# A change to a kernel

A Trainium2 kernel in Tile for eight cores. Each change is traced through the code before it is run; then its result is given, and at the end why.

## The inputs

From the reference program:

~~~python
kernel_name = 'mk_seq_preln_d1_jaxref_r8_30cbd6'
_drawn_inputs = setup_float32
def setup_float32(seed: int=0):
    np.random.seed(seed)
    _w = jnp.asarray
    def _L0_attn_setup():
        import jax, jax.numpy as jnp
        import numpy as np
        DIM = 128
        B, N = (8, 512)
        EPS = 1e-06
        key = jax.random.key(0)
        k1, k2, k3, k4 = jax.random.split(key, 4)
        x = jax.random.normal(k1, (B, N, DIM), dtype=jnp.float32)
        s = 1.0 / np.sqrt(DIM)
        W_qkv = jax.random.uniform(k2, (3 * DIM, DIM), jnp.float32, -s, s)
        W_out = jax.random.uniform(k3, (DIM, DIM), jnp.float32, -s, s)
        b_out = jax.random.uniform(k4, (DIM,), jnp.float32, -s, s)
        return {'x': x, 'W_qkv': W_qkv, 'W_out': W_out, 'b_out': b_out}
    _L0_attn_in = _L0_attn_setup()
    def _L0_ffn_setup():
        import math
        import jax, jax.numpy as jnp
        from jax import lax
        import numpy as np
        E = 16
        K = 2
        CF = 1.25
        key = jax.random.key(0)
        k0, k1, k2, k3, k4 = jax.random.split(key, 5)
        B, S, D, H = (2, 256, 128, 128)
        scale = 0.02
        return {'x': jax.random.normal(k0, (B, S, D), dtype=jnp.float32), 'router_w': jax.random.normal(k1, (D, E), dtype=jnp.float32) * scale, 'gate_w': jax.random.normal(k2, (E, D, H), dtype=jnp.float32) * scale, 'up_w': jax.random.normal(k3, (E, D, H), dtype=jnp.float32) * scale, 'down_w': jax.random.normal(k4, (E, H, D), dtype=jnp.float32) * scale}
    _L0_ffn_in = _L0_ffn_setup()
    _d = {'L0_attn_x': _L0_attn_in['x'], 'L0_attn_W_qkv': _L0_attn_in['W_qkv'], 'L0_attn_W_out': _L0_attn_in['W_out'], 'L0_attn_b_out': _L0_attn_in['b_out'], 'L0_ffn_router_w': _L0_ffn_in['router_w'], 'L0_ffn_gate_w': _L0_ffn_in['gate_w'], 'L0_ffn_up_w': _L0_ffn_in['up_w'], 'L0_ffn_down_w': _L0_ffn_in['down_w']}
    _x0 = _d['L0_attn_x']
    _d['L0_attn_x'] = jax.random.normal(jax.random.fold_in(jax.random.key(0), 1), (16, 256, 128), dtype=_x0.dtype)
    del _x0
    return _d
def setup_float32(seed=0):
    import zlib
    import numpy as np
    out = dict(_drawn_inputs(seed))
    spreads = {}
    factors = {'L0_ffn_router_w': 8.0, 'L0_ffn_gate_w': 8.0, 'L0_ffn_up_w': 8.0, 'L0_ffn_down_w': 8.0}
    for name, (base, spread) in spreads.items():
        noise = np.random.default_rng([zlib.crc32(name.encode()), seed]).standard_normal(out[name].shape)
        drawn = base * np.exp(spread * noise) if base else spread * noise
        out[name] = jnp.asarray(drawn.astype(out[name].dtype))
    for name, factor in factors.items():
        out[name] = (out[name] * factor).astype(out[name].dtype)
    return out
def setup_inputs():
    return {k: jnp.asarray(v).astype(jnp.bfloat16) for k, v in setup_float32(0).items()}
~~~

## The kernel

This version passes the check below.

~~~python
import itertools
import struct
import concourse.bass as bass
import concourse.tile as tile
from concourse import mybir
from concourse.libnrt import CoreAddress, get_dma_mask_from_physical
from concourse.replica_groups import logical_to_physical_core_id
F32 = mybir.dt.float32
BF16 = mybir.dt.bfloat16
AF = mybir.ActivationFunctionType
OP = mybir.AluOpType
AX = mybir.AxisListType
ET = mybir.EngineType
D = 128
E = 16
CAP = 640.0
OUT = 2
EPS_HI = struct.unpack("<f", struct.pack("<I", struct.unpack("<I", struct.pack("<f", 1e-6))[0] & 0xFFFF0000))[0]
ALL = ("core_a", "core_b", "hbm")
def input_shard_spec():
    return {"L0_attn_x": (ALL, None, None)}
def kernel(tc: tile.TileContext, ins: dict, outs: list) -> None:
    nc = tc.nc
    x_d = ins["L0_attn_x"]
    wqkv_d = ins["L0_attn_W_qkv"]
    wout_d = ins["L0_attn_W_out"]
    bout_d = ins["L0_attn_b_out"]
    rw_d = ins["L0_ffn_router_w"]
    gw_d = ins["L0_ffn_gate_w"]
    uw_d = ins["L0_ffn_up_w"]
    dw_d = ins["L0_ffn_down_w"]
    out = outs[0]
    V, S, G, T = nc.vector, nc.scalar, nc.gpsimd, nc.tensor
    with (
        tc.sbuf_pool(name="const", bufs=1) as cp,
        tc.sbuf_pool(name="work", bufs=1) as wp,
        tc.sbuf_pool(name="moe", bufs=3) as mp,
        tc.psum_pool(name="psR", bufs=1) as pr_,
        tc.psum_pool(name="psA", bufs=1, reuse_waits="tile") as pa,
        tc.manual_schedule(engines={ET.PE, ET.Activation, ET.DVE, ET.Pool, ET.SP}),
    ):
        x_sb = wp.tile([128, 2, 2, D], BF16, name="x_sb")
        nc.sync.dma_start(
            out=x_sb[:].rearrange("p b j d -> p b (j d)"),
            in_=x_d[:, :, :].rearrange("b (p j) d -> p b (j d)", j=2),
        )
        wout = cp.tile([128, D], BF16, name="wout")
        S.dma_start(out=wout[:], in_=wout_d[:, :])
        wqkv = cp.tile([128, 3, D], BF16, name="wqkv")
        nc.sync.dma_start(out=wqkv[:], in_=wqkv_d[:, :].rearrange("(c e) d -> e c d", c=3))
        bout = cp.tile([128, D], BF16, name="bout")
        nc.sync.dma_start(out=bout[:], in_=bout_d[:].partition_broadcast(128))
        rw = cp.tile([128, E], BF16, name="rw")
        nc.sync.dma_start(out=rw[:], in_=rw_d[:, :])
        gw = cp.tile([128, E, D], BF16, name="gw")
        uw = cp.tile([128, E, D], BF16, name="uw")
        dw = cp.tile([128, E, D], BF16, name="dw")
        for h in range(2):
            s = slice(8 * h, 8 * h + 8)
            nc.sync.dma_start(out=gw[:, s, :], in_=gw_d[s, :, :].rearrange("e d h -> d e h"))
            nc.sync.dma_start(out=uw[:, s, :], in_=uw_d[s, :, :].rearrange("e d h -> d e h"))
        nc.sync.dma_start(out=dw[:], in_=dw_d[:, :, :].rearrange("e d h -> d e h"))
        S.preload_act_table(AF.Sqrt)
        idb = cp.tile([128, 128], BF16, name="idb")
        eps1 = cp.tile([128, 1], F32, name="eps1")
        ones = cp.tile([128, 128], BF16, name="ones")
        mean_w = cp.tile([128, 128], BF16, name="mean_w")
        tri = cp.tile([128, 2, 128], BF16, name="tri")
        sel = cp.tile([8, 8], BF16, name="sel")
        vo = wp.tile([128, 4, 130], BF16, name="vo")
        V.memset(eps1[:], 1e-5)
        onef = cp.tile([1, 128], F32, name="onef")
        V.memset(onef[:], 1.0)
        eps6 = cp.tile([1, 2], BF16, name="eps6")
        V.memset(eps6[:, 0:1], EPS_HI)
        V.memset(eps6[:, 1:2], 1e-6 - EPS_HI)
        V.memset(ones[:], 1.0)
        V.memset(tri[:], 1.0)
        V.memset(mean_w[:], 1.0 / D)
        V.memset(sel[:], 1.0)
        V.memset(vo[:, :, 128:129], 1.0)
        G.affine_select(
            out=idb[:], in_=ones[:], pattern=[[1, 128]], base=0, channel_multiplier=-1,
            compare_op=OP.is_equal, fill=0.0,
        )
        x4 = x_sb[:].rearrange("p b j d -> p (b j) d")
        def bank(tag, shape, dt, name):
            return pa.tile(shape, dt, name=name, tag=tag)
        warm = pa.tile([128, 128], F32, name="warm", tag="W")
        def spin(n):
            for _ in range(n):
                T.matmul(warm[:], lhsT=ones[:], rhs=ones[:], start=True, stop=True)
        spin(24)
        def ln_sqrt(mv, rs, b):
            S.activation(out=rs[:, 2 * b:2 * b + 2, :], in_=mv[:, :, 1:2], func=AF.Sqrt, bias=eps1[:])
        def ln_apply(mv, rs, src, dst, b):
            V.reciprocal(out=rs[:, 2 * b:2 * b + 2, :], in_=rs[:, 2 * b:2 * b + 2, :])
            for j in range(2):
                t = 2 * b + j
                V.tensor_scalar(
                    out=dst[:, t, :], in0=src[:, t, :], scalar1=mv[:, j, 0:1], scalar2=rs[:, t, :],
                    op0=OP.subtract, op1=OP.mult,
                )
        B2 = range(2)
        rs1 = wp.tile([128, 4, 1], F32, name="rs1")
        xn = wp.tile([128, 4, D], BF16, name="xn")
        xnT = wp.tile([128, 4, 128], BF16, name="xnT")
        k_sb = wp.tile([128, 4, 128], BF16, name="k_sb")
        qT = wp.tile([128, 512], BF16, name="qT")
        kvw = wp.tile([128, 2, 130], BF16, name="kvw")
        wT_ps = pr_.tile([128, 3, 128], BF16, name="wT_ps", tag="rA")
        wT = cp.tile([128, 4, 128], BF16, name="wT")
        wvo_ps = pa.tile([128, 128], F32, name="wvo_ps", tag="V0")
        def bn(src, st, b):
            for j in range(2):
                V.bn_stats(out=st[:, j, :], in_=src[:, 2 * b + j, :])
        def aggr(st, mv):
            for j in range(2):
                V.bn_aggr(out=mv[:, j, :], in_=st[:, j, :])
        st1 = [wp.tile([128, 2, 6], F32, name=f"st1{b}") for b in B2]
        mv1 = [wp.tile([128, 2, 2], F32, name=f"mv1{b}") for b in B2]
        bn(x4, st1[0], 0)
        aggr(st1[0], mv1[0])
        bn(x4, st1[1], 1)
        T.transpose(wT_ps[:, 2, :], wout[:], idb[:])
        T.transpose(wT_ps[:, 0, :], wqkv[:, 0, :], idb[:])
        T.transpose(wT_ps[:, 1, :], wqkv[:, 1, :], idb[:])
        spin(4)
        ln_sqrt(mv1[0], rs1, 0)
        S.copy(out=wT[:, 3, :], in_=wT_ps[:, 2, :])
        S.copy(out=wT[:, 0:2, :], in_=wT_ps[:, 0:2, :])
        ln_apply(mv1[0], rs1, x4, xn, 0)
        aggr(st1[1], mv1[1])
        T.matmul(wvo_ps[:], lhsT=wqkv[:, 2, :], rhs=wT[:, 3, :], start=True, stop=True)
        ln_sqrt(mv1[1], rs1, 1)
        idf = cp.tile([128, 128], F32, name="idf")
        G.tensor_copy(out=idf[:], in_=idb[:])
        rwf = cp.tile([128, E], F32, name="rwf")
        G.tensor_copy(out=rwf[:], in_=rw[:])
        xb = wp.tile([128, 4, D], F32, name="xb")
        for b in B2:
            G.tensor_tensor(
                out=xb[:, 2 * b:2 * b + 2, :], in0=x4[:, 2 * b:2 * b + 2, :],
                in1=bout[:].unsqueeze(1).broadcast_to([128, 2, D]), op=OP.add,
            )
        for i in range(2):
            G.affine_select(
                out=tri[:, i, :], in_=tri[:, i, :], pattern=[[1, 128]], base=0, channel_multiplier=-1,
                compare_op=OP.is_gt if i == 0 else OP.is_ge, fill=0.0,
            )
        strict, incl = tri[:, 0, :], tri[:, 1, :]
        pid = nc.sync.partition_id()
        G.affine_select(
            out=sel[:], in_=sel[:], pattern=[[1, 8]], base=0, channel_multiplier=-1, compare_op=OP.is_gt, fill=0.0
        )
        selc = cp.tile([8, 1], BF16, name="selc")
        nc.sync.dma_start(out=selc[:], in_=sel[:, bass.ds(pid, 1)])
        pert = cp.tile([1, 4, E], F32, name="pert")
        G.iota(pert[:], pattern=[[0, 4], [1, E]], base=0, channel_multiplier=0, allow_small_or_imprecise_dtypes=True)
        G.tensor_scalar(out=pert[:], in0=pert[:], scalar1=-2.0e-6, scalar2=0.0, op0=OP.mult, op1=OP.add)
        every = [wp.tile([128, 8, 2, D], BF16, name=f"every{b}") for b in B2]
        cm_ps = pr_.tile([128, E], F32, name="cm_ps", tag="rA")
        rwc = cp.tile([128, E], F32, name="rwc")
        v_ps, num_ps, xnT_ps = [], [], []
        def xn_transpose(b):
            xnT_ps.append(bank(f"X{b}", [128, 2, 128], BF16, f"xnT_ps{b}"))
            for j in range(2):
                T.transpose(xnT_ps[b][:, j, :], xn[:, 2 * b + j, :], idb[:])
        k_ps, q_ps = [], []
        def keys(b):
            k_ps.append(bank(f"V{b}", [128, 2, 128], F32, f"k_ps{b}"))
            for j in range(2):
                T.matmul(k_ps[b][:, j, :], lhsT=xnT[:, 2 * b + j, :], rhs=wT[:, 1, :], start=True, stop=True)
        def relu_k(b):
            V.tensor_scalar(
                out=k_sb[:, 2 * b:2 * b + 2, :], in0=k_ps[b][:], scalar1=0.0, scalar2=1e-6, op0=OP.max, op1=OP.add
            )
        def values(b):
            v_ps.append(bank(f"X{b}", [128, 2, 128], F32, f"v_ps{b}"))
            for j in range(2):
                T.matmul(v_ps[b][:, j, :], lhsT=xnT[:, 2 * b + j, :], rhs=wT[:, 2, :], start=True, stop=True)
        def queries(b):
            q_ps.append(bank(f"Q{b}", [128, 256], F32, f"q_ps{b}"))
            T.matmul(
                q_ps[b][:], lhsT=wT[:, 0, :], rhs=xnT[:, 2 * b:2 * b + 2, :].rearrange("p t c -> p (t c)"),
                start=True, stop=True,
            )
        def v_evac(b):
            S.copy(out=vo[:, 2 * b:2 * b + 2, 0:128], in_=v_ps[b][:])
        def key_value(b):
            kvw_ps = bank(f"V{b}", [128, 129], F32, f"kvw_ps{b}")
            for j in range(2):
                T.matmul(kvw_ps[:], lhsT=k_sb[:, 2 * b + j, :], rhs=vo[:, 2 * b + j, 0:129], start=(j == 0), stop=(j == 1))
            S.copy(out=kvw[:, b, 0:129], in_=kvw_ps[:])
        def den_eps(b):
            n = bank(f"Q{b}", [128, 2, 256], F32, f"num_ps{b}")
            num_ps.append(n)
            for j in range(2):
                for i in range(2):
                    T.matmul(
                        n[:, j, 128:129], lhsT=ones[0:1, :], rhs=eps6[:, i:i + 1],
                        start=(i == 0 and j == 0), stop=False, skip_group_check=True,
                    )
        def numerator(b):
            for j in range(2):
                t = 2 * b + j
                T.matmul(
                    num_ps[b][:, j, 0:129], lhsT=qT[:, 128 * t:128 * t + 128], rhs=kvw[:, b, 0:129],
                    start=False, stop=True, skip_group_check=True,
                )
        xn_transpose(0)
        S.copy(out=wT[:, 2, :], in_=wvo_ps[:])
        V.tensor_copy(out=xnT[:, 0:2, :], in_=xnT_ps[0][:])
        ln_apply(mv1[1], rs1, x4, xn, 1)
        spin(3)
        T.matmul(cm_ps[:], lhsT=mean_w[:], rhs=rw[:], start=True, stop=True)
        keys(0)
        relu_k(0)
        values(0)
        queries(0)
        V.tensor_scalar(out=qT[:, 0:256], in0=q_ps[0][:], scalar1=0.0, scalar2=1e-6, op0=OP.max, op1=OP.add)
        V.tensor_tensor(out=rwc[:], in0=rwf[:], in1=cm_ps[:], op=OP.subtract)
        xn_transpose(1)
        v_evac(0)
        S.copy(out=xnT[:, 2:4, :], in_=xnT_ps[1][:])
        spin(2)
        key_value(0)
        den_eps(0)
        queries(1)
        keys(1)
        numerator(0)
        values(1)
        S.activation(out=qT[:, 256:512], in_=q_ps[1][:], func=AF.Relu)
        G.tensor_scalar(out=qT[:, 256:512], in0=qT[:, 256:512], scalar1=1e-6, scalar2=None, op0=OP.add)
        x1 = wp.tile([128, 4, D], F32, name="x1")
        z = wp.tile([128, 4, 1], F32, name="z")
        rs2 = wp.tile([128, 4, 1], F32, name="rs2")
        xn2 = wp.tile([128, 4, D], BF16, name="xn2")
        xTf = wp.tile([128, 4, 128], F32, name="xTf")
        xTb = wp.tile([128, 512], BF16, name="xTb")
        lgc = pr_.tile([128, 8, E], F32, name="lgc", tag="rA")
        lg, cnt_ps = lgc[:, 0:4, :], lgc[0:1, 4:8, :].rearrange("p (b k) e -> p b (k e)", b=2)
        def recip_den(b):
            s = slice(2 * b, 2 * b + 2)
            V.reciprocal(out=z[:, s, :], in_=num_ps[b][:, :, 128:129])
        def x1_transpose(b):
            ps = bank(f"X{b}", [128, 2, 128], F32, f"x1T{b}")
            for j in range(2):
                T.transpose(ps[:, j, :], x1[:, 2 * b + j, :], idf[:])
            return ps
        def logits(b):
            for t in (2 * b, 2 * b + 1):
                T.matmul(
                    lgc[:, t, :], lhsT=xTf[:, t, :], rhs=rwc[:], start=False, stop=True, skip_group_check=True
                )
        def xn2_transpose(b):
            xT = bank(f"Q{b}", [128, 2, 128], BF16, f"xT{b}")
            for j in range(2):
                T.transpose(xT[:, j, :], xn2[:, 2 * b + j, :], idb[:])
            return xT
        def residual1(t):
            V.scalar_tensor_tensor(
                out=x1[:, t, :], in0=num_ps[t // 2][:, t % 2, 0:128], scalar=z[:, t, :], in1=xb[:, t, :],
                op0=OP.mult, op1=OP.add,
            )
        T.matmul(
            lg, lhsT=onef[:], rhs=pert[:].rearrange("p t e -> p (t e)"), start=True, stop=False, skip_group_check=True
        )
        recip_den(0)
        relu_k(1)
        v_evac(1)
        key_value(1)
        den_eps(1)
        spin(4)
        numerator(1)
        residual1(0)
        residual1(1)
        st2 = [wp.tile([128, 2, 6], F32, name=f"st2{b}") for b in B2]
        mv2 = [wp.tile([128, 2, 2], F32, name=f"mv2{b}") for b in B2]
        bn(x1, st2[0], 0)
        aggr(st2[0], mv2[0])
        recip_den(1)
        ps0 = x1_transpose(0)
        ln_sqrt(mv2[0], rs2, 0)
        residual1(2)
        V.reciprocal(out=rs2[:, 0:2, :], in_=rs2[:, 0:2, :])
        residual1(3)
        bn(x1, st2[1], 1)
        aggr(st2[1], mv2[1])
        S.copy(out=xTf[:, 0:2, :], in_=ps0[:])
        spin(10)
        for t, tag in ((2, "X1"), (3, "V1")):
            ps1 = bank(tag, [128, 128], F32, f"x1T{t}")
            T.transpose(ps1[:], x1[:, t, :], idf[:])
            S.copy(out=xTf[:, t, :], in_=ps1[:])
        G.tensor_scalar(
            out=xn2[:, 0, :], in0=x1[:, 0, :], scalar1=mv2[0][:, 0, 0:1], scalar2=rs2[:, 0, :],
            op0=OP.subtract, op1=OP.mult,
        )
        GP, UP, SG, US = {}, {}, {}, {}
        gbanks, ubanks = itertools.cycle(("V0", "W", "Q0")), itertools.cycle(("X0", "V1", "X1", "Q1"))
        def project(ps, w, e, b):
            c = slice(0, 512) if b is None else slice(256 * b, 256 * b + 256)
            T.matmul(ps[:, c], lhsT=w[:, e, :], rhs=xTb[:, c], start=True, stop=True, skip_group_check=True)
        def gate(e, b=None):
            if e not in GP:
                GP[e] = bank(next(gbanks), [128, 512], F32, f"g_ps{e}")
            project(GP[e], gw, e, b)
        def up(e, b=None):
            if e not in UP:
                UP[e] = bank(next(ubanks), [128, 512], F32, f"u_ps{e}")
            project(UP[e], uw, e, b)
        logits(0)
        ln_sqrt(mv2[1], rs2, 1)
        V.tensor_scalar(
            out=xn2[:, 1, :], in0=x1[:, 1, :], scalar1=mv2[0][:, 1, 0:1], scalar2=rs2[:, 1, :],
            op0=OP.subtract, op1=OP.mult,
        )
        xT0 = xn2_transpose(0)
        logits(1)
        S.copy(out=xTb[:, 0:256], in_=xT0[:].rearrange("p t c -> p (t c)"))
        S.preload_act_table_set("silu_and_others")
        gate(0, 0)
        up(0, 0)
        ln_apply(mv2[1], rs2, x1, xn2, 1)
        xT1 = xn2_transpose(1)
        gate(1, 0), up(1, 0)
        gate(2, 0), up(2, 0)
        m8 = wp.tile([128, 4, 8], F32, name="m8")
        for t in range(4):
            V.max(out=m8[:, t, :], in_=lgc[:, t, :])
        V.tensor_copy(out=xTb[:, 256:512], in_=xT1[:].rearrange("p t c -> p (t c)"))
        h_all = wp.tile([128, E, 512], BF16, name="h_all")
        hw = wp.tile([128, 4, E, 128], BF16, name="hw")
        WB = wp.tile([128, 4, E, 128], BF16, name="WB")
        def silu(e):
            SG[e] = mp.tile([128, 512], BF16, name="sg", bufs=6)
            S.activation(out=SG[e][:], in_=GP[e][:], func=AF.Silu)
        def evac(e):
            US[e] = mp.tile([128, 512], BF16, name="us", bufs=4)
            S.copy(out=US[e][:], in_=UP[e][:])
        def mul(eng, e):
            u = US[e] if e in US else UP[e]
            eng.tensor_tensor(out=h_all[:, e, :], in0=u[:], in1=SG[e][:], op=OP.mult)
        def weigh(eng, t, a, b):
            eng.tensor_tensor(
                out=hw[:, t, a:b, :], in0=h_all[:, a:b, 128 * t:128 * t + 128], in1=WB[:, t, a:b, :], op=OP.mult
            )
        oh = wp.tile([128, 4, 2, E], BF16, name="oh")
        oht = oh[:].rearrange("p t k e -> p t (k e)")
        dl = wp.tile([128, 4, E + 1], F32, name="dl")
        th = wp.tile([128, 4, E + 1], F32, name="th")
        om = wp.tile([128, 4, E + 1], F32, name="om")
        r = wp.tile([128, 4, E + 1], F32, name="r")
        w2 = wp.tile([128, 4, 1], F32, name="w2")
        zn = wp.tile([128, 4, 1], F32, name="zn")
        zs = wp.tile([128, 4, 1], F32, name="zs")
        xz = wp.tile([128, 2, D], BF16, name="xz")
        ohe = wp.tile([128, 4, 2, E], F32, name="ohe")
        wk = wp.tile([128, 4, 2, E], F32, name="wk")
        wmf = wp.tile([128, OUT], F32, name="wmf")
        sc = wp.tile([128, OUT, D], BF16, name="sc")
        wm = wp.tile([128, 8, 4, 2], BF16, name="wm")
        wr = wp.tile([8, 8, 128], BF16, name="wr")
        cntf = wp.tile([1, 2, 32], BF16, name="cntf")
        allc = wp.tile([8, 2, 32], BF16, name="allc")
        V.tensor_tensor(
            out=oh[:], in0=lg.unsqueeze(2).broadcast_to([128, 4, 2, E]),
            in1=m8[:, :, 0:2].unsqueeze(3).broadcast_to([128, 4, 2, E]), op=OP.is_equal,
        )
        V.tensor_tensor(out=dl[:, :, E:E + 1], in0=m8[:, :, 1:2], in1=m8[:, :, 0:1], op=OP.subtract)
        V.tensor_tensor(
            out=dl[:, :, 0:E], in0=lg, in1=m8[:, :, 0:1].broadcast_to([128, 4, E]), op=OP.subtract
        )
        V.tensor_tensor(out=dl[:], in0=dl[:], in1=rs2[:].broadcast_to([128, 4, E + 1]), op=OP.mult)
        gate(0, 1)
        silu(0)
        for b in B2:
            for j in range(2):
                T.matmul(
                    cnt_ps[:, b, :], lhsT=ones[:, 0:1], rhs=oht[:, 2 * b + j, :], start=False, stop=(j == 1),
                    skip_group_check=True,
                )
        V.tensor_copy(out=cntf[:], in_=cnt_ps)
        up(0, 1)
        S.activation(out=th[:], in_=dl[:], func=AF.Tanh, scale=0.5)
        gate(1, 1)
        silu(1)
        up(1, 1), gate(2, 1)
        silu(2)
        with tc.collective(replica_groups=[list(range(8))], shared_outs=[allc[:]], sems=1) as cc:
            (recv,) = cc.sems
            inc = cc.remote_dma_broadcast_einops(
                allc[:].rearrange("p b f -> p (b f)"), cntf[:].rearrange("p b f -> p (b f)"), remote_sem=recv,
                repeat="R p f -> S (R p) f",
            )
            cc.wait_inc(recv, inc, acquire=[allc[:]])
        G.tensor_scalar(out=om[:], in0=th[:], scalar1=-1.0, scalar2=1.0, op0=OP.mult, op1=OP.add)
        G.tensor_scalar(out=w2[:], in0=th[:, :, E:E + 1], scalar1=1.0, scalar2=None, op0=OP.add)
        G.tensor_tensor(out=ohe[:, :, 1, :], in0=oh[:, :, 1, :], in1=w2[:].broadcast_to([128, 4, E]), op=OP.mult)
        G.tensor_copy(out=ohe[:, :, 0, :], in_=oh[:, :, 0, :])
        mul(V, 0)
        V.reciprocal(out=r[:, :, E:E + 1], in_=om[:, :, E:E + 1])
        G.tensor_tensor(
            out=ohe[:, :, 1, :], in0=ohe[:, :, 1, :], in1=r[:, :, E:E + 1].broadcast_to([128, 4, E]), op=OP.mult
        )
        gate(3)
        silu(3)
        cum_ps = pr_.tile([128, 2, 2, 32], F32, name="cum_ps", tag="rA")
        ohv = oh[:].rearrange("p (b j) k e -> p b j (k e)", b=2)
        def acc(o, l, rhs, first=False, last=False):
            T.matmul(o, lhsT=l, rhs=rhs, start=first, stop=last, skip_group_check=True)
        acc(cum_ps[:], strict, ohv[:, :, 1:2, :].broadcast_to([128, 2, 2, 32]), first=True)
        acc(cum_ps[:, :, 0, :], strict, ohv[:, :, 0, :])
        acc(cum_ps[:, :, 1, :], incl, ohv[:, :, 0, :])
        for j in range(2):
            acc(cum_ps[:, 1, :, :], ones[:], ohv[:, 0, j:j + 1, :].broadcast_to([128, 2, 32]))
        for b in B2:
            acc(
                cum_ps[:].rearrange("p b j f -> p (b j) f"), selc[:].broadcast_to([8, 128]),
                allc[:, b:b + 1, :].broadcast_to([8, 4, 32]), last=(b == 1),
            )
        mul(V, 1)
        V.scalar_tensor_tensor(
            out=wk[:].rearrange("p t k e -> p t (k e)"), in0=cum_ps[:].rearrange("p b j f -> p (b j) f"), scalar=CAP,
            in1=ohe[:].rearrange("p t k e -> p t (k e)"), op0=OP.is_lt, op1=OP.mult,
        )
        V.tensor_tensor(
            out=wm[:].rearrange("p l t g -> p t g l"),
            in0=wk[:, :, 0, :].rearrange("p t (g l) -> p t g l", g=2),
            in1=wk[:, :, 1, :].rearrange("p t (g l) -> p t g l", g=2), op=OP.add,
        )
        G.tensor_tensor(out=wmf[:], in0=wk[:, 3, 0, 0:OUT], in1=wk[:, 3, 1, 0:OUT], op=OP.add)
        gate(4)
        silu(4)
        up(2, 1)
        mul(V, 2)
        up(3), gate(5)
        evac(3)
        mul(G, 3)
        silu(5)
        V.reciprocal(out=r[:, :, 0:E], in_=om[:, :, 0:E])
        wr_ps = pr_.tile([8, 8, 128], BF16, name="wr_ps", tag="rA")
        for l in range(8):
            T.transpose(wr_ps[:, l, :], wm[:, l, :, :].rearrange("p t g -> p (t g)"), idb[:])
        V.tensor_copy(out=wr[:], in_=wr_ps[:])
        for g in range(2):
            for t in range(4):
                row = 2 * t + g
                lo = OUT if (t, g) == (3, 0) else 0
                nc.sync.dma_start(
                    out=WB[:, t, 8 * g + lo:8 * g + 8, :].rearrange("p e c -> p (e c)"),
                    in_=wr[row:row + 1, lo:8, :].rearrange("o l c -> o (l c)").unsqueeze(1).broadcast_to(
                        [1, 128, 128 * (8 - lo)]
                    ),
                )
        up(5), up(4)
        evac(5)
        mul(G, 5)
        mul(V, 4)
        V.tensor_reduce(out=zn[:], in_=r[:, :, 0:E], axis=AX.X, op=OP.add)
        gate(6)
        silu(6)
        up(6)
        mul(V, 6)
        V.tensor_scalar(out=zn[:], in0=zn[:], scalar1=2.0, scalar2=-16.0, op0=OP.mult, op1=OP.add)
        G.tensor_tensor(out=xz[:], in0=x1[:, 0:2, :], in1=zn[:, 0:2, :].broadcast_to([128, 2, D]), op=OP.mult)
        gate(7)
        silu(7)
        up(7), gate(8)
        silu(8)
        mul(V, 7)
        up(8)
        V.reciprocal(out=zs[:], in_=zn[:])
        mul(V, 8)
        gate(9)
        silu(9)
        up(9), gate(10)
        silu(10)
        mul(V, 9)
        up(10), gate(11)
        silu(11)
        o_ps = [None] * 4
        def down(t, a, z, first=False, last=False):
            for e in range(a, z):
                T.matmul(
                    o_ps[t][:], lhsT=hw[:, t, e, :], rhs=dw[:, e, :], start=(first and e == a), stop=(last and e == z - 1),
                    skip_group_check=True,
                )
        def finish(t):
            S.mul(every[t // 2][:, 0, t % 2, :], o_ps[t][:], zs[:, t, :])
        def finish_add(t):
            V.scalar_tensor_tensor(
                out=every[t // 2][:, 0, t % 2, :], in0=o_ps[t][:], scalar=zs[:, t, :], in1=x1[:, t, :], op0=OP.mult, op1=OP.add
            )
        def residual_in(t):
            T.matmul(o_ps[t][:], lhsT=idb[:], rhs=xz[:, t, :], start=False, stop=False, skip_group_check=True)
        weigh(G, 0, 0, 5)
        mul(V, 10)
        weigh(V, 0, 5, 8)
        up(11), gate(12)
        evac(11)
        mul(G, 11)
        silu(12)
        weigh(V, 1, 0, 8)
        up(12), gate(13)
        silu(13)
        mul(V, 12)
        up(13), gate(14)
        evac(13)
        silu(14)
        o_ps[0] = pr_.tile([128, 128], F32, name="o_ps0", tag="rA")
        up(14), gate(15)
        SG[15] = mp.tile([128, 512], BF16, name="sg", bufs=6)
        US[15] = mp.tile([128, 512], BF16, name="us", bufs=4)
        mul(G, 13)
        weigh(G, 2, 0, 3)
        weigh(G, 3, 4, 8)
        weigh(G, 3, 8, 10)
        weigh(V, 2, 3, 8)
        mul(V, 14)
        up(15)
        for b in B2:
            c = slice(256 * b, 256 * b + 256)
            S.activation(out=SG[15][:, c], in_=GP[15][:, c], func=AF.Silu)
            S.copy(out=US[15][:, c], in_=UP[15][:, c])
        def mul_last(b):
            c = slice(256 * b, 256 * b + 256)
            V.tensor_tensor(out=h_all[:, 15, c], in0=US[15][:, c], in1=SG[15][:, c], op=OP.mult)
        for t in (1, 2):
            o_ps[t] = bank(next(gbanks), [128, 128], F32, f"o_ps{t}")
        o_ps[3] = bank(next(ubanks), [128, 128], F32, "o_ps3")
        out3 = bank(next(ubanks), [128, 4, 128], F32, "out3")
        def outputs(a, z):
            for e in range(a, z):
                T.matmul(
                    out3[:, e, :], lhsT=h_all[:, e, 384:512], rhs=dw[:, e, :], start=True, stop=True,
                    skip_group_check=True,
                )
        def weigh_outputs(a, z):
            for e in range(a, z):
                S.mul(sc[:, e, :], out3[:, e, :], wmf[:, e:e + 1])
        def add_outputs(a, z):
            for e in range(a, z):
                T.matmul(o_ps[3][:], lhsT=idb[:], rhs=sc[:, e, :], start=(e == 0), stop=False, skip_group_check=True)
        down(0, 0, 8, first=True)
        residual_in(0)
        down(1, 0, 8, first=True)
        residual_in(1)
        mul_last(0)
        down(2, 3, 8, first=True)
        outputs(0, OUT)
        weigh_outputs(0, OUT)
        weigh(V, 0, 8, 12)
        weigh(V, 0, 12, 16)
        down(0, 8, 12)
        down(0, 12, 16, last=True)
        finish(0)
        weigh(V, 1, 8, 12)
        weigh(V, 1, 12, 16)
        down(2, 0, 3)
        down(1, 8, 12)
        down(1, 12, 16, last=True)
        finish(1)
        add_outputs(0, OUT)
        mul_last(1)
        weigh(V, 3, OUT, 4)
        weigh(V, 2, 8, 12)
        down(2, 8, 12)
        down(3, OUT, 8)
        weigh(V, 2, 12, 16)
        down(2, 12, 16, last=True)
        weigh(V, 3, 10, 12)
        down(3, 8, 12)
        weigh(V, 3, 12, 16)
        finish_add(2)
        down(3, 12, 16, last=True)
        finish_add(3)
        parts = [(0, 0, 1), (0, 1, 1), (1, 0, 1), (1, 1, 1)]
        with tc.collective(
            replica_groups=[list(range(8))], shared_outs=[ev[:, 1:, :, :] for ev in every], sems=4
        ) as cc:
            for arm in tc.SwitchCoreId([ET.Pool], n=128):
                rank = arm.logical % 8
                phys = [
                    logical_to_physical_core_id(arm.logical - rank + q, arm.node_id_4) for q in range(8)
                ]
                masks = [get_dma_mask_from_physical(p, phys[0]) for p in phys]
                peer = CoreAddress.from_physical(phys[0])
                if rank == 0:
                    cc.wait_entry_barrier(synchronizes=[])
                for i, (b, j, n) in enumerate(parts):
                    if rank > 0:
                        cc.remote_dma(
                            every[b][:, rank, j:j + n, :].rearrange("p j d -> p (j d)"),
                            every[b][:, 0, j:j + n, :].rearrange("p j d -> p (j d)"),
                            remote_sem=cc.sems[i], pid=peer.pnc, routing_id=peer.rid, dma_engine_mask=masks[rank],
                        )
                    else:
                        cc.wait_inc(
                            cc.sems[i], sum(bin(m).count("1") for m in masks[1:]),
                            acquire=[every[b][:, 1:, j:j + n, :]],
                        )
        o_v = out[:, :, :].rearrange("(r b) (p j) d -> b p r (j d)", b=2, j=2)
        def store(eng, b, r0, r1):
            eng.dma_start(out=o_v[b][:, r0:r1, :], in_=every[b][:, r0:r1, :, :].rearrange("p r j d -> p r (j d)"))
        for arm in tc.SwitchCoreId([ET.SP], n=128):
            if arm.logical % 8 == 0:
                store(nc.sync, 0, 0, 1)
                store(nc.sync, 0, 1, 8)
                store(nc.sync, 1, 0, 1)
                store(nc.sync, 1, 1, 8)
~~~

## The check

Each version is built for the chip and then run in the instruction-level simulator with its race detector on. The run must end, and the outputs must be finite and agree with the reference within bounds. A version can fail by a data race, a semaphore race, a deadlock, NaN or inf, wrong values, a read of memory that it has not written, or a refusal by the build. The simulator fills memory that was never written with NaN and refuses most reads of bytes that still belong to an earlier tile. Tile gives a tile its slot at its first write; tiles of one tag take their slots in the order in which the code first writes them, while other ready work may be reordered; a deadlock over slots is found when the kernel is built. The race detector takes semaphore waits and drains, with what follows from them, as order. Queue order serves between TensorE's matmuls and transposes, except in the row-tile case below; on another engine it does not order a compute instruction's write after an earlier compute instruction's read, whatever the distance. It also counts as data races, when nothing orders them, two engines on one PSUM bank and 32-partition quadrant, reads included; two matmuls from different row tiles of one tiling mode into one bank and quadrant; and two Pool instructions in which different Q7 cores both read or both write the same 16 partitions, the cores being counted from each operand's start partition. A wait on an engine's compute instruction covers its earlier compute instructions. Most reads of SBUF or PSUM bytes last written under another tensor's name are refused, padding included.

## Change 1, to the kernel above

~~~diff
--- before.py
+++ after.py
@@ -14,7 +14,7 @@
 D = 128
 E = 16
 CAP = 640.0
-OUT = 2
+OUT = 3
 EPS_HI = struct.unpack("<f", struct.pack("<I", struct.unpack("<I", struct.pack("<f", 1e-6))[0] & 0xFFFF0000))[0]
 ALL = ("core_a", "core_b", "hbm")
 def input_shard_spec():
@@ -564,12 +564,12 @@
         finish(1)
         add_outputs(0, OUT)
         mul_last(1)
-        weigh(V, 3, OUT, 4)
         weigh(V, 2, 8, 12)
         down(2, 8, 12)
-        down(3, OUT, 8)
         weigh(V, 2, 12, 16)
         down(2, 12, 16, last=True)
+        weigh(V, 3, OUT, 4)
+        down(3, OUT, 8)
         weigh(V, 3, 10, 12)
         down(3, 8, 12)
         weigh(V, 3, 12, 16)
~~~

### Trace

1. Hunks. (a) `OUT = 2` becomes `OUT = 3`. It touches `wmf` ([128,3] F32), `sc` ([128,3,128] BF16), the slice feeding `wmf`, `lo` in the WB stores, `outputs`, `weigh_outputs`, `add_outputs`, `weigh(V, 3, OUT, 4)` and `down(3, OUT, 8)`. (b) `weigh(V, 3, OUT, 4)` and `down(3, OUT, 8)` move below `down(2, 12, 16, last=True)`. They touch `hw[:,3]`, `o_ps[3]`, and the DVE and PE order. No tag is added.

2. Is every expert of token tile 3 counted exactly once? `outputs(0, OUT)` covers e=0,1,2 unweighted. `down(3, OUT, 8)` covers 3..7, then `down(3, 8, 12)` and `down(3, 12, 16, last=True)` cover 8..15. That is 3+5+4+4 = 16, with no overlap.

3. Is every `hw[:,3]` entry written before `down` reads it? Entry 3 comes from `weigh(V, 3, 3, 4)`, 4..7 from `weigh(G, 3, 4, 8)`, 8..9 from `weigh(G, 3, 8, 10)`, 10..11 and 12..15 from the V calls. Each stands in the code before its `down`, the moved pair included. Entries 0..2 are unwritten, and nothing reads them.

4. WB, row for (t,g)=(3,0): row = 6, lo = 3. The destination `WB[:, 3, 3:8, :]` has 640 elements per partition. The source `wr[6:7, 3:8, :]` broadcasts to [1,128,128*(8-3)] = [1,128,640], so the counts agree. Does any reader need `WB[:,3,0:3]`? The lowest is `weigh(V, 3, 3, 4)`, which reads entry 3, and that is the first one stored. The other seven stores keep lo=0.

5. `wmf` comes from `wk[:, 3, 0, 0:3] + wk[:, 3, 1, 0:3]`, shape [128,3] on both sides, all SBUF, a legal Pool operation. `wk` is fully written by the preceding `V.scalar_tensor_tensor`. The scalar `wmf[:, 2:3]` used by `S.mul` is therefore written, at a 4-byte offset multiple.

6. Does `out3` have room for e=2? Its shape is [128,4,128] F32, 2048 bytes, one bank; e=2 uses bytes 1024..1535. Each matmul has `start=True`. By the Trainium skill's PSUM page that clears bits over the bank but leaves data, and no group accumulates there, so the products for e=0 and 1 survive.

7. The e=2 product needs `h_all[:, 2, 384:512]`. `mul(V, 2)` writes all 512 columns long before, from `up(2, 0)` plus `up(2, 1)`. `dw[:, 2, :]` is loaded whole.

8. Which bank is `out3`? gbanks: sixteen gates end at index 15 (V0), so `o_ps1` takes W and `o_ps2` takes Q0. ubanks: sixteen ups end at Q1, so `o_ps3` takes X0 (last held by u_ps12, read by `mul(V, 12)`), and `out3` takes V1 (u_ps13, read by `evac(13)`). Both readers precede the new writes, and the cycle is unaltered by OUT.

9. Could PE write `out3` while ACT reads it? `outputs(0, 3)` issues all three matmuls before the first `S.mul`. Tile tracks same-bank pairs of two engines in a tensor, so the ACT reads follow; no later PE write goes to V1. Closed.

10. `o_ps[3]` accumulation: `add_outputs` e=0 has `start=True`, e=1,2 do not. `down(3, 3, 8)` passes first=False, so it adds. Is X0 hit by another start between? The matmuls between go to W and Q0. The final stop is at e=15. `sc[:, 2, :]` is written by `weigh_outputs` before `add_outputs` reads it.

11. Moved order, could it lock? DVE: mul_last(1), weigh 2[8:12], 2[12:16], 3[3:4], 3[10:12], 3[12:16], `finish_add(2)`. PE: down 2[8:12], 2[12:16], 3[3:8], 3[8:12], 3[12:16]. Each PE entry waits on DVE work earlier than any DVE wait on PE here. `finish_add(2)` waits for down 2, which needs only the first two weighs and older work. `finish_add(3)` waits for the last down, whose weigh precedes it. No cycle.

12. `o_ps[2]` is read by `finish_add(2)` in bank Q0, while PE then writes X0. Distinct banks, so no collision arises.

13. Space: `sc` grows 256 bytes and `wmf` 4 bytes per partition; small. Precision: the e=2 term is rounded to BF16 after its product, where before its weighted input was rounded; comparable in size to the path for e=0,1.

14. Nothing found. The riskiest new access is the wider WB gap at expert 2, closed by `weigh(V, 3, OUT, 4)` and `down(3, OUT, 8)` both starting at 3. The new e=2 `out3` slot is closed by the shape `[128, 4, 128]`. The forecast is that this version should pass.

Verdict before the run: it passes the check (chance of passing: 95 in 100).

### Result

The version passed the check.

## Why change 1 passed

A near version read memory that it had not written, or went out of bounds:

~~~text
concourse.bass_interp.WorkerFailure: Worker process crashed during simulation: 1 (exit code 1), 2 (exit code 1), 3 (exit code 1), 4 (exit code 1), 5 (exit code 1), 6 (exit code 1), 7 (exit code 1), 8 (exit code 1)
Worker 1 raised RuntimeError: Attempt to read data for sbuf tensor hw_384 (id: 54) accessed memory that's uninitialized
(The other workers' errors are in this exception's `raised`, and on stderr.)
~~~

From that version to this one:

~~~diff
--- before.py
+++ after.py
@@ -569,6 +569,6 @@
         weigh(V, 2, 12, 16)
         down(2, 12, 16, last=True)
+        weigh(V, 3, OUT, 4)
         down(3, OUT, 8)
-        weigh(V, 3, OUT, 4)
         weigh(V, 3, 10, 12)
         down(3, 8, 12)
~~~

With `OUT = 3`, expert 3 of token tile 3 is the first one taken through `hw`. Its product in `down(3, OUT, 8)` reads `hw[:, 3, 3, :]`, and `weigh(V, 3, OUT, 4)` is the only writer of those bytes; `weigh(G, 3, 4, 8)` begins at 4. This version moves both calls below `down(2, 12, 16, last=True)` and keeps the weigh ahead of the down, so Tile records a write followed by a read and makes TensorE wait for VectorE.

The near version differs only in that pair's order: `down(3, OUT, 8)` came first. Its message names the tensor, "sbuf tensor hw_384", as uninitialized. The entry is not named; entry 3 is likely, being the only one of 3..7 whose writer then stood later. Dependencies come from the order in which the code is traced, so a read traced before its write has nothing to wait for.

The rest of the change holds because these bounds follow `OUT`: `lo`, `wmf`, `sc`, `outputs`, `weigh_outputs`, `add_outputs` and both moved calls; the fixed 4 in `out3` and in `weigh(V, 3, OUT, 4)` still fits. Experts 0 to 2 go through `out3`, and 3 to 15 through `hw`, 16 in all. `WB[:, 3, 0:3, :]` and `hw[:, 3, 0:3, :]` stay unwritten and unread.

The trace in hindsight. The forecast was right. Step 3 decided it: it lists the writer of each `hw[:,3]` entry and notes "the moved pair included", the order that the near version broke.

Step 8 is true where it says "`o_ps3` takes X0 (last held by u_ps12" and "`out3` takes V1 (u_ps13". Ups are created in the order 0, 1, 2, 3, 5, 4, 6 to 15; the last, u_ps15, is the sixteenth and takes Q1, so u_ps12 holds X0 and u_ps13 V1. Step 10 is false in one detail, "The matmuls between go to W and Q0": from `add_outputs(0, OUT)` to `down(3, OUT, 8)` only the two `down(2, ...)` calls stand, which write Q0, since the last `down(1, ...)`, on W, comes before `add_outputs`. Its conclusion, that no other start touches X0 there, holds. Step 13's 256 and 4 bytes also recount.

The pass settles the doubts about values, `out3` and the moved order in the simulator; the chip was not run.

To carry over. When a split constant moves and a write and read pair is relocated, list each slice's only writer and confirm its call still stands before the reader's in the code; Tile orders only what was traced first.
